# A change to a kernel

A Trainium2 kernel in raw Bass. Each change is traced through the code before it is run; then its result is given, and at the end why.

## The inputs

From the reference program:

~~~python
kernel_name = 'mk_xattn_seq_d1_seqx_r8_ac7d20'
_drawn_inputs = setup_inputs
def setup_inputs(seed: int=0):
    np.random.seed(seed)
    _w = jnp.asarray
    def _rec_inputs():
        import jax
        import jax.numpy as jnp
        _rk = jax.random.key(seed)
        x = -0.0002928 + 1 * jax.random.normal(jax.random.fold_in(_rk, 1), (16, 64, 256), jnp.float32)
        _lenS = 64 - jax.random.randint(jax.random.fold_in(_rk, 7), (16,), 0, max(1, 64 // 4) + 1, jnp.int32)
        _lenS2 = 64 - jax.random.randint(jax.random.fold_in(_rk, 8), (16,), 0, max(1, 64 // 4) + 1, jnp.int32)
        _ctx_2048P = jax.random.normal(jax.random.fold_in(_rk, 11), (16, 16, 256), jnp.float32)
        _ctx_2048c = jax.random.dirichlet(jax.random.fold_in(_rk, 511), 0.3 * jnp.ones((16,), jnp.float32), (16, 64))
        _ctx_2048t = jnp.einsum('bsk,bkd->bsd', _ctx_2048c, _ctx_2048P)
        _ctx_2048t = _ctx_2048t * jax.lax.rsqrt(jnp.mean(jnp.square(_ctx_2048t)) + 1e-12) * 0.953939
        ctx_2048 = -1.39393e-06 + 0.999914 * (_ctx_2048t + 0.3 * jax.random.normal(jax.random.fold_in(_rk, 611), (16, 64, 256), jnp.float32))
        return (x, ctx_2048)
    x, ctx_2048 = _rec_inputs()
    def _L0_xattn_setup():
        import jax, jax.numpy as jnp
        import numpy as np
        N, C, S, S2, H, CTX = (4, 64, 256, 256, 8, 64)
        EPS = 1e-05
        key = jax.random.key(seed)
        ks = jax.random.split(key, 6)
        sd = lambda fan: 1.0 / np.sqrt(fan)
        return {'input': jax.random.normal(ks[0], (N, C, S), jnp.float32), 'context': jax.random.normal(ks[1], (N, CTX, S2), jnp.float32), 'gamma': jnp.ones((C,), jnp.float32), 'beta': jnp.zeros((C,), jnp.float32), 'Wq': jax.random.normal(ks[2], (C * H, C), jnp.float32) * sd(C), 'bq': jnp.zeros((C * H,), jnp.float32), 'Wkv': jax.random.normal(ks[3], (C * H * 2, CTX), jnp.float32) * sd(CTX), 'bkv': jnp.zeros((C * H * 2,), jnp.float32), 'Wo': jax.random.normal(ks[4], (C, C * H), jnp.float32) * sd(C * H), 'bo': jnp.zeros((C,), jnp.float32)}
    _L0_xattn_all = _L0_xattn_setup()
    _L0_xattn_in = {k: v for k, v in _L0_xattn_all.items() if k in ('gamma', 'beta', 'Wq', 'bq', 'Wkv', 'bkv', 'Wo', 'bo')}
    del _L0_xattn_all
    return {'x': x, 'ctx_2048': ctx_2048, 'L0_xattn_gamma': _L0_xattn_in['gamma'], 'L0_xattn_beta': _L0_xattn_in['beta'], 'L0_xattn_Wq': _L0_xattn_in['Wq'], 'L0_xattn_bq': _L0_xattn_in['bq'], 'L0_xattn_Wkv': _L0_xattn_in['Wkv'], 'L0_xattn_bkv': _L0_xattn_in['bkv'], 'L0_xattn_Wo': _L0_xattn_in['Wo'], 'L0_xattn_bo': _L0_xattn_in['bo']}
def setup_inputs(seed=0):
    import zlib
    import numpy as np
    out = dict(_drawn_inputs(seed))
    spreads = {'L0_xattn_gamma': (1.0, 0.2),
     'L0_xattn_beta': (0.0, 0.1),
     'L0_xattn_bq': (0.0, 0.1),
     'L0_xattn_bkv': (0.0, 0.1),
     'L0_xattn_bo': (0.0, 0.1)}
    factors = {}
    for name, (base, spread) in spreads.items():
        noise = np.random.default_rng([zlib.crc32(name.encode()), seed]).standard_normal(out[name].shape)
        drawn = base * np.exp(spread * noise) if base else spread * noise
        out[name] = jnp.asarray(drawn.astype(out[name].dtype))
    for name, factor in factors.items():
        out[name] = (out[name] * factor).astype(out[name].dtype)
    return out
~~~

## The kernel

This version passes the check below. Parts that the changes do not touch are left out, as marked.

~~~python
import concourse.bass as bass
import concourse.mybir as mybir
from concourse.alu_op_type import AluOpType as ALU
from contextlib import ExitStack
N, C, S, H = 16, 64, 256, 8
P = 128
KT = S // P
PAIRS = H // 2
EPS = 1e-5
DIRECT = 2
T_EARLY = 6
T_AHEAD, MAX_AHEAD, AV_BEHIND = 14, 12, 3
CHUNK = 4
PIECES = ((0, 1), (1, 2), (2, 4), (4, 8), (8, 12), (12, 16))
U_TOP = 16384.0
U_W = C + 2
W_V, W_O, W_BV = 0, H * C, 2 * H * C
W_BO = W_BV + H
W_GAMMA, W_BETA = W_BO + 1, W_BO + 2
W_COLS = W_BETA + 1
def xattn_program(nc, x_in, x_tiles_in, ctx_in, ctx_flat_in, wq_in, wk_in, w_in, out):
    fp32, fp32r, fp16 = mybir.dt.float32, mybir.dt.float32r, mybir.dt.float16
    ACT = mybir.ActivationFunctionType
    X = mybir.AxisListType.X
    stack = ExitStack()
    with stack:
        def sb(name, shape, dt):
            return stack.enter_context(nc.sbuf_tensor(name, shape, dt))
        def ps(name, shape):
            return stack.enter_context(nc.psum_tensor(name, shape, fp32))
        def sem(name):
            return stack.enter_context(nc.semaphore(name))
# ... lines 33 to 53 left out
        b_sb = p_full[:, 0, :]
# ... lines 55 to 62 left out
        z_2 = sb("z_2", [P, KT, 2 * C], fp32)
        z_1 = sb("z_1", [P, KT, C], fp32)
# ... lines 65 to 79 left out
        tops = sb("tops", [P, 2], fp32)
# ... lines 81 to 85 left out
        ps_max = ps("ps_max", [P, 2, KT * S])
# ... lines 87 to 90 left out
        Z_W = C + 1
# ... lines 92 to 96 left out
        pool_xn, dve_ones = sem("pool_xn"), sem("dve_ones")
# ... lines 98 to 100 left out
        dve_tops, dve_bound, dve_scale, dve_bo, dve_uscale, pool_b, dve_alo = sem("dve_tops"), sem("dve_bound"), sem("dve_scale"), sem("dve_bo"), sem("dve_uscale"), sem("pool_b"), sem("dve_alo")
        act_table, act_root, act_ahi, act_xhi, act_b = sem("act_table"), sem("act_root"), sem("act_ahi"), sem("act_xhi"), sem("act_b")
        pe_mean, pe_var, pe_a, pe_bw, pe_tops, pe_bound = sem("pe_mean"), sem("pe_var"), sem("pe_a"), sem("pe_bw"), sem("pe_tops"), sem("pe_bound")
        dma_xseq = [sem(f"dma_xseq{b}") for b in range(2)]
        dma_cmax = [sem(f"dma_cmax{b}") for b in range(2)]
        dma_cseq = [sem(f"dma_cseq{b}") for b in range(2)]
        dma_negmax = [sem(f"dma_negmax{b}") for b in range(2)]
        dma_out = [sem(f"dma_out{b}") for b in range(2)]
        pe_t, pe_s1, pe_s2, pe_av = sem("pe_t"), sem("pe_s1"), sem("pe_s2"), sem("pe_av")
        pe_u, pe_mt, pe_y = sem("pe_u"), sem("pe_mt"), sem("pe_y")
        act_thi, act_phi, act_p = sem("act_thi"), sem("act_phi"), sem("act_p")
        dve_tlo, dve_max, dve_inv, dve_zn = sem("dve_tlo"), sem("dve_max"), sem("dve_inv"), sem("dve_zn")
        dve_ulo, dve_y = sem("dve_ulo"), sem("dve_y")
        act_uhi, act_mt = sem("act_uhi"), sem("act_mt")
        pool_plo, pool_z4, dve_z2, dve_z1 = sem("pool_plo"), sem("pool_z4"), sem("dve_z2"), sem("dve_z1")
        block = stack.enter_context(nc.Block())
        def need(eng, s, count):
            if not (isinstance(count, int) and count <= 0):
                eng.wait_ge(s, count)
        def at(n, h, shift):
            dn, head = divmod(h + shift, H)
            seq = n + dn
            if isinstance(seq, int) and not 0 <= seq < N:
                return None
            return seq, dn, head
        def peeled_step(n, h, at_n, at_h):
            return isinstance(n, int) and (n, h) == (at_n, at_h)
        def direct(m):
            return isinstance(m, int) and m < DIRECT
        def chunks_by(n, m):
            return N // CHUNK if n == FIRST - 1 else m // CHUNK + 1
        def pieces_by(n, m):
            return len(PIECES) if n == FIRST - 1 else next(p for p, (_, end) in enumerate(PIECES) if m < end) + 1
        def t_banks(turn):
            return 3 if isinstance(turn, int) and turn < T_EARLY else 1
        def t_bank(turn):
            return (ps_t[:], ps_z[:, 0], ps_z[:, 1])[turn % 3 if t_banks(turn) == 3 else 0]
        PREPARE_X = {(-1, 7): 3, (0, 5): 4, (1, 3): 5}
        FIRST, LAST = 2, 11
        def run(eng, step):
            for n in range(-3, FIRST):
                for h in range(H):
                    step(n, n // 2, n % 2, h)
            with eng.Fori(FIRST // 2, (LAST + 1) // 2) as pair:
                for par in range(2):
                    for h in range(H):
                        step(pair * 2 + par, pair, par, h)
            for n in range(LAST + 1, N + 2):
                for h in range(H):
                    step(n, n // 2, n % 2, h)
        def fills(half, par, dn):
            return half + (par + dn) // 2 + 1
        def chunk(c):
            return slice(c * CHUNK, (c + 1) * CHUNK)
        def load_ctx(eng, c):
            for part in range(2):
                eng.dma_start(ctx_raw[part * C:(part + 1) * C, chunk(c)], ctx_in[:, chunk(c), :]).then_inc(dma_c[c], 16)
        @block.sync
        def _(sp):
            for c in range(N // CHUNK):
                sp.dma_start(x_res[:, chunk(c), :], x_tiles_in[:, chunk(c), :]).then_inc(dma_xt[c], 16)
            sp.dma_start(x_raw[:, chunk(0), :], x_in[:, chunk(0), :]).then_inc(dma_x[0], 16)
            load_ctx(sp, 0)
            sp.dma_start(ctx_spread, ctx_flat_in).then_inc(dma_flat, 16)
            load_ctx(sp, 1)
            sp.dma_start(x_raw[:, CHUNK:N, :], x_in[:, CHUNK:N, :]).then_inc(dma_x[1], 16)
            for c in range(2, N // CHUNK):
                load_ctx(sp, c)
            x_from, x_to, c_from = x_all[:].bitcast(fp32), x_seq[:].bitcast(fp32), c_all[:].bitcast(fp32)
            c_to, c_max_to, rows_from = c_seq[:].bitcast(fp32), c_max[:].bitcast(fp32), neg_max_rows[:].bitcast(fp32)
            t_b_to = t_b[:].bitcast(fp32)
            def step(n, half, par, h):
                if h == 3 and (e := at(n, 0, -2 * H)):
                    m, dn, _ = e
                    need(sp, dve_y, m + 1)
                    sp.dma_start(out[:, bass.ds(m, 1), :], x_res[:, bass.ds(m, 1), :]).then_inc(dma_out[par], 16)
                if h == 1 and (e := at(n, 0, H)):
                    m, dn, _ = e
                    q = (par + dn) % 2
                    need(sp, pe_s2, (n - 1) * H + H)
                    if isinstance(n, int):
                        need(sp, pool_c_lo, chunks_by(n, m))
                    for slot, rows in ((0, P), (1, C)):
                        sp.dma_start(c_to[0:rows, q, slot:slot + 1, :], c_from[0:rows, bass.ds(m, 1), :]).then_inc(dma_cseq[q], 16)
                if h == 5 and (e := at(n, 0, 3 * H)) and not direct(e[0]):
                    m, dn, _ = e
                    q = (par + dn) % 2
                    need(sp, pe_t, (n + 1) * PAIRS + PAIRS)
                    need(sp, pe_s1, (n + 1) * H + H)
                    if isinstance(n, int):
                        need(sp, act_xhi, pieces_by(n, m))
                        need(sp, dve_xlo, pieces_by(n, m))
                        need(sp, pool_c_lo, chunks_by(n, m))
                    for slot, rows in ((0, P), (1, C)):
                        sp.dma_start(x_to[0:rows, q, slot:slot + 1, :], x_from[0:rows, bass.ds(m, 1), :]).then_inc(dma_xseq[q], 16)
                    sp.dma_start(c_max_to[:, q:q + 1, :], c_from[:, bass.ds(m, 1), :]).then_inc(dma_cmax[q], 16)
                if h == 6 and (e := at(n, 0, H)):
                    m, dn, _ = e
                    q = (par + dn) % 2
                    need(sp, act_mt, m + 1)
                    sp.dma_start(t_b_to[C:C + 1, q, :, :].rearrange("o h (t s) -> o (h t) s", t=KT),
                                 rows_from[:, q, :]).then_inc(dma_negmax[q], 16)
            run(sp, step)
            for b in range(2):
                sp.wait_ge(dma_out[b], 16 * (N // 2))
        @block.tensor
        def _(pe):
            mm = nc.tensor.matmul
            def products_a(bank):
                for h in range(bank * H // 2, (bank + 1) * H // 2):
                    col = h % (H // 2) * 2 * C
                    last = mm(ps_max[:, bank, col:col + 2 * C].rearrange("p (d c) -> p d c", d=2), wq_bq[:, h, :],
                              wk_sb[:, h:h + 1, :].broadcast_to([C, 2, C]), start=True, stop=True)
                last.then_inc(pe_a, 1)
            pe.wait_ge(dma_qk, 16 * 2)
            products_a(0)
            pe.wait_ge(pool_const, 4)
            pe.wait_ge(dve_stats, N)
            for a in range(2):
                last = mm(ps_m[:, a * N:(a + 1) * N], mean_w[:], stats[:, :, 1 + 3 * a], start=True, stop=True)
            last.then_inc(pe_mean, 1)
            products_a(1)
            pe.wait_ge(dve_q, 1)
            mm(ps_m[:, 64:64 + 2 * N], mean_w[:], dev2[:].rearrange("p n a -> p (n a)"), start=True, stop=True).then_inc(pe_var, 1)
            pe.wait_ge(dma_w, 16 * 2)
            for h in range(H):
                wo_h = w_sb[0:C, W_O + h * C:W_O + (h + 1) * C]
                for half in range(2):
                    rows = slice(half * C, (half + 1) * C)
                    mm(ps_sc[rows, 0, h * C:(h + 1) * C], w_sb[0:C, W_V + h * C:W_V + (h + 1) * C], wo_h, start=True, stop=True)
                    last = mm(ps_sc[rows, 1, 0:1], wo_h, w_sb[0:C, W_BV + h:W_BV + h + 1], start=(h == 0), stop=(h == H - 1))
            last.then_inc(pe_bw, 1)
            def step(n, half, par, h):
                if peeled_step(n, h, -2, 5):
                    pe.wait_ge(dve_tops, 2)
                    nc.tensor.transpose(ps_m[0:1, 0:P], tops[:, 0:1], ident[:])
                    nc.tensor.transpose(ps_m[0:1, P:2 * P], tops[:, 1:2], ident[:]).then_inc(pe_tops, 1)
                if peeled_step(n, h, -2, 7):
                    pe.wait_ge(dve_bound, 1)
                    mm(ps_m[:, S:S + 1], ones_row[:], u_bound[:], start=True, stop=True).then_inc(pe_bound, 1)
                if h % 2 == 0 and (e := at(n, h, T_AHEAD)):
                    m, dn, head = e
                    q, turn = (par + dn) % 2, m * PAIRS + head // 2
                    if direct(m):
# ... lines 245 to 295 left out
                if e := at(n, h, -AV_BEHIND):
# ... lines 297 to 303 left out
                    for qt in range(KT):
                        qs = slice(qt * P, (qt + 1) * P)
                        z0 = (qt * 2 + head % 2) * Z_W
                        for kt in range(KT):
                            u_h, u_l = u_hi[:, q, kt, head, 0:Z_W], u_lo[:, q, kt, head, :]
                            mm(ps_z[:, bank, z0:z0 + Z_W], p_hi[:, buf, kt, qs], u_h, start=(kt == 0), stop=False)
                            mm(ps_z[:, bank, z0:z0 + C], p_hi[:, buf, kt, qs], u_l, start=False, stop=False)
                            last = mm(ps_z[:, bank, z0:z0 + Z_W], p_lo[:, buf, kt, qs], u_h, start=False, stop=(kt == KT - 1))
                    last.then_inc(pe_av, 1)
                if h == 1 and (e := at(n, 0, -2 * H)):
                    m, dn, _ = e
                    need(pe, dve_z1, m + 1)
                    if at(n, 0, 0):
                        need(pe, dve_ulo, 2 * (n + 1))
                    nc.tensor.transpose(ps_m[:, 0:P], z_1[:].rearrange("p t c -> p (t c)"), ident[:]).then_inc(pe_y, 1)
                if h in (3, 7) and (e := at(n, 0, H)):
                    m, dn, _ = e
                    q, kt = (par + dn) % 2, h // 4
                    keys = slice(kt * P, (kt + 1) * P)
                    if kt == 0:
                        need(pe, dma_cseq[q], 32 * fills(half, par, dn))
                        if isinstance(m, int) and m == 0:
                            need(pe, pool_b, 3)
                        need(pe, dve_y, n - 1)
                    else:
                        need(pe, act_mt, n + 2)
                    mm(ps_m[:], c_seq[:, q, 0, keys], b_w[:, 0, :], start=True, stop=False)
                    mm(ps_m[:], c_seq[0:C, q, 1, keys], b_w[0:C, 1, :], start=False, stop=True).then_inc(pe_u, 1)
                if h == 5 and (e := at(n, 0, H)):
                    m, dn, _ = e
                    need(pe, dve_max, (m + 1) * H)
                    need(pe, dve_ulo, 2 * m + 1)
                    nc.tensor.transpose(ps_m[0:H * KT, 0:P], neg_max[:, (par + dn) % 2, :, :].rearrange("p h t -> p (h t)"),
                                        ident[:]).then_inc(pe_mt, 1)
            run(pe, step)
        @block.scalar
        def _(act):
            act.dma_start(wq_bq, wq_in).then_inc(dma_qk, 16)
            act.dma_start(wk_sb, wk_in).then_inc(dma_qk, 16)
            act.dma_start(w_sb[0:C, :], w_in).then_inc(dma_w, 16)
            act.dma_start(w_sb[C:P, W_BO:W_COLS], w_in[:, W_BO:W_COLS]).then_inc(dma_w, 16)
            act.wait_ge(pool_const, 3)
            nc.scalar.activation(warm[:], ones_row[:, 0:1], ACT.Sqrt).then_inc(act_table, 1)
            def a_high(bank):
                def hi(to, rows):
                    nc.scalar.activation(to[:, bank * H // 2:(bank + 1) * H // 2, :].rearrange("p h c -> p (h c)"), ps_max[rows, bank, :],
                                         ACT.Copy, scale=C ** -0.5).then_inc(act_ahi, 1)
                act.wait_ge(pe_a, bank + 1)
                hi(a_hi[0:C], slice(0, C))
                hi(a_lo[C:C + 1], slice(C, C + 1))
                hi(a_hi[C:P], slice(0, C))
            def x_high(p):
                first, end = PIECES[p]
                if first < CHUNK:
                    act.wait_ge(dve_xn, end)
                else:
                    act.wait_ge(pool_xn, end - CHUNK)
                piece = xn[:, p % 2, 0:end - first, :]
                if first < DIRECT:
                    for slot in range(2):
                        last = nc.scalar.activation(x_seq[0:C, first:end, slot, :], piece, ACT.Copy)
                else:
                    last = nc.scalar.activation(x_all[0:C, first:end, :], piece, ACT.Copy)
                last.then_inc(act_xhi, 1)
            act.wait_ge(pool_a0, 1)
            a_high(0)
            act.wait_ge(dve_var, 1)
            nc.scalar.activation(root[:], var[:], ACT.Sqrt).then_inc(act_root, 1)
            a_high(1)
            act.wait_ge(act_table, 1)
            nc.scalar.activation(warm[:], ones_row[:, 0:1], ACT.Exp).then_inc(act_table, 1)
            x_high(0)
            x_high(1)
            act.wait_ge(pe_bw, 1)
            nc.scalar.activation(b_sb, ps_sc[:, 0, :], ACT.Copy).then_inc(act_b, 1)
            x_high(2)
            def step(n, half, par, h):
                if (p := PREPARE_X.get((n, h)) if isinstance(n, int) else None):
                    x_high(p)
                if h % 2 == 0 and (e := at(n, h, T_AHEAD)):
                    m, dn, head = e
                    need(act, pe_t, m * PAIRS + head // 2 + 1)
                    need(act, pe_s2, (m - 2) * H + head + 2)
                    nc.scalar.activation(t_a[:, (par + dn) % 2, head:head + 2, :].rearrange("p h s -> p (h s)"),
                                         t_bank(m * PAIRS + head // 2), ACT.Copy).then_inc(act_thi, 1)
                if e := at(n, h, 0):
                    m, dn, head = e
                    buf = head % 4
                    scores = ps_sc[:, head % 2, :]
                    need(act, pe_s2, m * H + head + 1)
                    need(act, pe_av, m * H + head - 3)
                    nc.scalar.activation(p_hi[:, buf, :, :].rearrange("p t s -> p (t s)"), scores, ACT.Exp).then_inc(act_phi, 1)
                    need(act, pool_plo, m * H + head - 1)
                    nc.scalar.activation(p_full[:, head % 2, :], scores, ACT.Exp).then_inc(act_p, 1)
                if h in (3, 7) and (e := at(n, 0, H)):
                    m, dn, _ = e
                    q, kt = (par + dn) % 2, h // 4
                    need(act, pe_u, 2 * m + kt + 1)
                    need(act, pe_av, (n - 1) * H + H)
                    if isinstance(m, int):
                        need(act, pool_u1, 1)
                    nc.scalar.activation(u_hi[:, q, kt, :, 0:C], ps_m[:].rearrange("p (h c) -> p h c", h=H), ACT.Copy).then_inc(act_uhi, 1)
                if h == 5 and (e := at(n, 0, H)):
                    m, dn, _ = e
                    q = (par + dn) % 2
                    need(act, pe_mt, m + 1)
                    need(act, dma_negmax[q], 16 * (fills(half, par, dn) - 1))
                    nc.scalar.activation(neg_max_rows[:, q, :], ps_m[0:H * KT, 0:P], ACT.Copy).then_inc(act_mt, 1)
            run(act, step)
        @block.gpsimd
        def _(pool):
            nc.gpsimd.memset(ident[:], 0.0).then_inc(pool_const, 1)
            nc.gpsimd.memset(mean_w[:], 1.0 / (2 * P)).then_inc(pool_const, 1)
            nc.gpsimd.memset(ones_row[:], 1.0).then_inc(pool_const, 1)
            pool.wait_ge(pool_const, 3)
            nc.gpsimd.affine_select(out=ident[:], in_=ident[:], compare_op=ALU.not_equal, fill=1.0, base=0,
                                    pattern=[[-1, P]], channel_multiplier=1).then_inc(pool_const, 1)
            pool.wait_ge(pool_const, 4)
            nc.gpsimd.memset(a_lo[C:P].bitcast(fp32), 0.0).then_inc(pool_a0, 1)
            pool.wait_ge(pool_a0, 1)
            nc.gpsimd.memset(u_hi[:, :, :, :, C:U_W], 1.0).then_inc(pool_u1, 1)
            pool.wait_ge(pool_u1, 1)
            def split_ctx(c):
                pool.wait_ge(dma_c[c], 32)
                nc.gpsimd.tensor_scalar(c_all[:, chunk(c), :], ctx_raw[:, chunk(c), :], 1.0, 1.0, ALU.mult, ALU.mult).then_inc(pool_c_hi, 1)
                pool.wait_ge(pool_c_hi, c + 1)
                nc.gpsimd.tensor_tensor(c_all[C:P, chunk(c), :], ctx_raw[C:P, chunk(c), :], c_all[C:P, chunk(c), :].bitcast(fp32),
                                        ALU.subtract).then_inc(pool_c_lo, 1)
                pool.wait_ge(pool_c_lo, c + 1)
            def normalise(p):
                first, end = PIECES[p]
                pool.wait_ge(dma_x[1], 16)
                pool.wait_ge(dve_scale, 1)
                need(pool, act_xhi, p - 1)
                need(pool, dve_xlo, p - 1)
                for n in range(first, end):
                    nc.gpsimd.tensor_scalar(xn[:, p % 2, n - first, :], x_raw[:, n, :], xn_scale[0:C, n:n + 1], xn_shift[0:C, n:n + 1],
                                            ALU.mult, ALU.add).then_inc(pool_xn, 1)
                pool.wait_ge(pool_xn, end - CHUNK)
            split_ctx(0)
            split_ctx(1)
            normalise(3)
            pool.wait_ge(dve_uscale, 1)
            nc.gpsimd.tensor_scalar(b_sb, b_sb, 1.0, u_scale[:], ALU.mult, ALU.mult).then_inc(pool_b, 1)
            pool.wait_ge(pool_b, 1)
            nc.gpsimd.tensor_scalar(b_w[:, 0, :], b_sb, 1.0, 1.0, ALU.mult, ALU.mult).then_inc(pool_b, 1)
            pool.wait_ge(pool_b, 2)
            nc.gpsimd.tensor_tensor(b_w[0:C, 1, :], b_sb[0:C], b_w[0:C, 0, :].bitcast(fp32), ALU.subtract).then_inc(pool_b, 1)
            pool.wait_ge(pool_b, 3)
            split_ctx(2)
            split_ctx(3)
            pool.wait_ge(dve_bo, 1)
            nc.gpsimd.tensor_scalar(x_res[:], x_res[:], 1.0, bo2[:], ALU.mult, ALU.add).then_inc(pool_xb, 1)
            def step(n, half, par, h):
                if peeled_step(n, h, 0, 1):
                    normalise(4)
                if peeled_step(n, h, 0, 6):
                    normalise(5)
                if e := at(n, h, 0):
                    m, dn, head = e
                    buf = head % 4
                    need(pool, act_p, m * H + head + 1)
                    need(pool, pe_av, m * H + head - 3)
                    nc.gpsimd.tensor_tensor(p_lo[:, buf, :, :].rearrange("p t s -> p (t s)"), p_full[:, head % 2, :],
                                            p_hi[:, buf, :, :].rearrange("p t s -> p (t s)"), ALU.subtract).then_inc(pool_plo, 1)
                if h == 3 and (e := at(n, 0, -H)):
                    m, dn, _ = e
                    z = z_n[:, (par + dn) % 2, :, :]
                    need(pool, dve_zn, (m + 1) * PAIRS)
                    need(pool, dve_z2, m)
                    nc.gpsimd.tensor_tensor(z_4[:], z[:, :, 0:4 * C], z[:, :, 4 * C:8 * C], ALU.add).then_inc(pool_z4, 1)
            run(pool, step)
        @block.vector
        def _(dve):
            steps = [0]
            def chain(instruction):
                steps[0] += 1
                instruction.then_inc(dve_step, 1)
                dve.wait_ge(dve_step, steps[0])
            def normalise(p):
                first, end = PIECES[p]
                need(dve, act_xhi, p - 1)
                need(dve, dve_xlo, p - 1)
                for n in range(first, end):
                    nc.vector.tensor_scalar(xn[:, p % 2, n - first, :], x_raw[:, n, :], xn_scale[0:C, n:n + 1], xn_shift[0:C, n:n + 1],
                                            ALU.mult, ALU.add).then_inc(dve_xn, 1)
            def x_low(p):
                first, end = PIECES[p]
                dve.wait_ge(act_xhi, p + 1)
                to = x_seq[:, first:end, 0, :] if first < DIRECT else x_all[:, first:end, :]
                nc.vector.tensor_tensor(to[C:P], xn[:, p % 2, 0:end - first, :], to[0:C].bitcast(fp32), ALU.subtract).then_inc(dve_xlo, 1)
            def a_low(bank):
                dve.wait_ge(act_ahi, 3 * bank + 2)
                for to, hi in ((slice(0, C), a_hi[0:C]), (slice(C + 32, C + 33), a_lo[C:C + 1])):
                    heads = slice(bank * H // 2, (bank + 1) * H // 2)
                    nc.vector.scalar_tensor_tensor(out=a_lo[to, heads, :].rearrange("p h c -> p (h c)"), in0=ps_max[to, bank, :],
                                                   scalar=C ** -0.5, in1=hi[:, heads, :].bitcast(fp32).rearrange("p h c -> p (h c)"),
                                                   op0=ALU.mult, op1=ALU.subtract).then_inc(dve_alo, 1)
            nc.vector.memset(x_seq[C:P, :, 1, :].bitcast(fp32), 1.0).then_inc(dve_ones, 1)
            nc.vector.memset(c_seq[C:P, :, 1, :].bitcast(fp32), 1.0).then_inc(dve_ones, 1)
            for n in range(N):
                if n % CHUNK == 0:
                    dve.wait_ge(dma_xt[n // CHUNK], 16)
                nc.vector.bn_stats(stats[:, n, :], x_res[:, n, :]).then_inc(dve_stats, 1)
            dve.wait_ge(pe_mean, 1)
            chain(nc.vector.tensor_reduce(mu[:], ps_m[:, 0:2 * N].rearrange("p (a n) -> p n a", a=2), X, ALU.add))
            mu2 = mu[:].rearrange("p (n a) -> p n a", a=1).broadcast_to([P, N, 2])
            parts = stats[:].rearrange("p n (a k) -> p n a k", a=2)
            chain(nc.vector.tensor_tensor(dev[:], parts[:, :, :, 1], mu2, ALU.subtract))
            chain(nc.vector.tensor_tensor(dev2[:], dev[:], dev[:], ALU.mult))
            nc.vector.scalar_tensor_tensor(out=dev2[:], in0=parts[:, :, :, 2], scalar=2.0 / P, in1=dev2[:], op0=ALU.mult,
                                           op1=ALU.add).then_inc(dve_q, 1)
            dve.wait_ge(pe_var, 1)
            chain(nc.vector.tensor_reduce(var[:], ps_m[:, 64:64 + 2 * N].rearrange("p (n a) -> p n a", a=2), X, ALU.add))
            nc.vector.tensor_scalar_add(var[:], var[:], EPS).then_inc(dve_var, 1)
            dve.wait_ge(act_root, 1)
            chain(nc.vector.reciprocal(y0[:], root[:]))
            chain(nc.vector.tensor_tensor(y1[:], y0[:], y0[:], ALU.mult))
            chain(nc.vector.tensor_tensor(y1[:], y1[:], var[:], ALU.mult))
            chain(nc.vector.tensor_scalar(y2[:], y1[:], -0.5, 1.5, ALU.mult, ALU.add))
            chain(nc.vector.tensor_tensor(rstd[:], y0[:], y2[:], ALU.mult))
            dve.wait_ge(dma_w, 16 * 2)
            chain(nc.vector.tensor_scalar(xn_scale[0:C], rstd[0:C], w_sb[0:C, W_GAMMA:W_GAMMA + 1], None, ALU.mult))
            chain(nc.vector.tensor_tensor(xn_shift[0:C], mu[0:C], xn_scale[0:C], ALU.mult))
            nc.vector.tensor_scalar(xn_shift[0:C], xn_shift[0:C], -1.0, w_sb[0:C, W_BETA:W_BETA + 1], ALU.mult, ALU.add).then_inc(dve_scale, 1)
            dve.wait_ge(dve_scale, 1)
            dve.wait_ge(dma_x[0], 16)
            normalise(0)
            a_low(0)
            x_low(0)
            normalise(1)
            a_low(1)
            x_low(1)
            dve.wait_ge(dma_flat, 16)
            nc.vector.tensor_reduce(tops[:, 0:1], ctx_spread, X, ALU.max, apply_absolute_value=True).then_inc(dve_tops, 1)
            dve.wait_ge(act_b, 1)
            nc.vector.tensor_reduce(tops[:, 1:2], b_sb, X, ALU.max, apply_absolute_value=True).then_inc(dve_tops, 1)
            dve.wait_ge(pe_bw, 1)
            nc.vector.tensor_tensor(bo2[:], ps_sc[:, 1, 0:1], w_sb[:, W_BO:W_BO + 1], ALU.add).then_inc(dve_bo, 1)
            normalise(2)
            x_low(2)
            def step(n, half, par, h):
                if peeled_step(n, h, -2, 7):
                    dve.wait_ge(pe_tops, 1)
                    chain(nc.vector.tensor_reduce(top[:], ps_m[0:1, 0:2 * P].rearrange("p (a q) -> p a q", a=2), X, ALU.max))
                    nc.vector.tensor_tensor(u_bound[:], top[:, 0:1], top[:, 1:2], ALU.mult).then_inc(dve_bound, 1)
                if peeled_step(n, h, -1, 0):
                    dve.wait_ge(pe_bound, 1)
                    chain(nc.vector.tensor_scalar(u_unscale[:], ps_m[:, S:S + 1], C / U_TOP, 1e-30, ALU.mult, ALU.max))
                    nc.vector.reciprocal(u_scale[:], u_unscale[:]).then_inc(dve_uscale, 1)
                if (p := PREPARE_X.get((n, h)) if isinstance(n, int) else None):
                    x_low(p)
                if h % 2 == 0 and (e := at(n, h, T_AHEAD)):
                    m, dn, head = e
                    q = (par + dn) % 2
# ... lines 559 to 570 left out
                if e := at(n, h, MAX_AHEAD):
                    m, dn, head = e
                    need(dve, pe_s1, m * H + head + 1)
                    nc.vector.tensor_reduce(neg_max[:, (par + dn) % 2, head, :],
                                            ps_max[:, head % 2, :].rearrange("p (t s) -> p t s", t=KT), X, ALU.max,
                                            negate=True).then_inc(dve_max, 1)
                if e := z_step:
                    m, dn, head = e
                    need(dve, dve_inv, m * PAIRS + head // 2 + 1)
                    nc.vector.tensor_tensor(z_n[:, (par + dn) % 2, :, head // 2 * P:(head // 2 + 1) * P].rearrange("p t (k c) -> p t k c", k=2),
                                            sums[:, :, :, 0:C], inv.broadcast_to([P, KT, 2, C]), ALU.mult).then_inc(dve_zn, 1)
                if h == 5 and (e := at(n, 0, -H)):
                    m, dn, _ = e
                    need(dve, pool_z4, m + 1)
                    nc.vector.tensor_tensor(z_2[:], z_4[:, :, 0:2 * C], z_4[:, :, 2 * C:4 * C], ALU.add).then_inc(dve_z2, 1)
                if h == 7 and (e := at(n, 0, -H)):
                    m, dn, _ = e
                    need(dve, dve_z2, m + 1)
                    need(dve, pe_y, m)
                    nc.vector.tensor_tensor(z_1[:], z_2[:, :, 0:C], z_2[:, :, C:2 * C], ALU.add).then_inc(dve_z1, 1)
                if h == 1 and (e := at(n, 0, -2 * H)):
                    m, dn, _ = e
                    q = (par + dn) % 2
                    need(dve, pe_y, m + 1)
                    if isinstance(m, int):
                        need(dve, pool_xb, 1)
                    nc.vector.scalar_tensor_tensor(out=x_res[:, bass.ds(m, 1), :], in0=ps_m[:, 0:P].rearrange("p (o s) -> p o s", o=1),
                                                   scalar=u_unscale[:], in1=x_res[:, bass.ds(m, 1), :], op0=ALU.mult,
                                                   op1=ALU.add).then_inc(dve_y, 1)
                if h in (3, 7) and (e := at(n, 0, H)):
                    m, dn, _ = e
                    q, kt = (par + dn) % 2, h // 4
                    need(dve, act_uhi, 2 * m + kt + 1)
                    nc.vector.tensor_tensor(u_lo[:, q, kt, :, :], ps_m[:].rearrange("p (h c) -> p h c", h=H), u_hi[:, q, kt, :, 0:C],
                                            ALU.subtract).then_inc(dve_ulo, 1)
            run(dve, step)
def kernel(x, ctx_2048, L0_xattn_gamma, L0_xattn_beta, L0_xattn_Wq, L0_xattn_bq, L0_xattn_Wkv, L0_xattn_bkv, L0_xattn_Wo,
           L0_xattn_bo):
# ... lines 609 to 611 left out
    def heads(w):
        w = np.asarray(w).reshape(H, C, -1)
        return w.transpose(1, 0, 2).reshape(C, -1)
# ... lines 615 to 632 left out
    ins = [nc.dram_tensor(k, a.shape, mybir.dt.float32, kind="ExternalInput").ap() for k, a in arrays.items()]
    out = nc.dram_tensor("out", (P, N, P), mybir.dt.float32, kind="ExternalOutput").ap()
# ... lines 635 to 639 left out
~~~

## The check

Each version is built for the chip and then run in the instruction-level simulator with its race detector on. The run must end, and the outputs must be finite and agree with the reference within bounds. A version can fail by a data race, a semaphore race, a deadlock, NaN or inf, wrong values, a read of memory that it has not written, or a refusal by the build. The simulator fills memory that was never written with NaN and refuses most reads of bytes that still belong to an earlier tile.

## Change 1, to the kernel above

~~~diff
--- before.py
+++ after.py
@@ -112,7 +112,7 @@
         dve_tlo, dve_max, dve_inv, dve_zn = sem("dve_tlo"), sem("dve_max"), sem("dve_inv"), sem("dve_zn")
         dve_ulo, dve_y = sem("dve_ulo"), sem("dve_y")
         act_uhi, act_mt = sem("act_uhi"), sem("act_mt")
-        pool_plo, pool_z4, dve_z2, dve_z1 = sem("pool_plo"), sem("pool_z4"), sem("dve_z2"), sem("dve_z1")
+        pool_plo, pool_z4, dve_z2, pool_z1 = sem("pool_plo"), sem("pool_z4"), sem("dve_z2"), sem("pool_z1")
         block = stack.enter_context(nc.Block())
         def need(eng, s, count):
             if not (isinstance(count, int) and count <= 0):
@@ -135,7 +135,7 @@
             return 3 if isinstance(turn, int) and turn < T_EARLY else 1
         def t_bank(turn):
             return (ps_t[:], ps_z[:, 0], ps_z[:, 1])[turn % 3 if t_banks(turn) == 3 else 0]
-        PREPARE_X = {(-1, 7): 3, (0, 5): 4, (1, 3): 5}
+        PREPARE_X = {(-1, 1): 2, (0, 0): 3, (0, 5): 4, (1, 3): 5}
         FIRST, LAST = 2, 11
         def run(eng, step):
             for n in range(-3, FIRST):
@@ -148,6 +148,12 @@
             for n in range(LAST + 1, N + 2):
                 for h in range(H):
                     step(n, n // 2, n % 2, h)
+        def u_step(n, h):
+            if isinstance(n, int) and (n, h) in ((-1, 7), (0, 1)):
+                return 0, -n, n + 1
+            if h in (3, 7) and not (isinstance(n, int) and n < 0) and (e := at(n, 0, H)):
+                return e[0], 1, h // 4
+            return None
         def fills(half, par, dn):
             return half + (par + dn) // 2 + 1
         def chunk(c):
@@ -214,12 +220,12 @@
                 last.then_inc(pe_a, 1)
             pe.wait_ge(dma_qk, 16 * 2)
             products_a(0)
+            products_a(1)
             pe.wait_ge(pool_const, 4)
             pe.wait_ge(dve_stats, N)
             for a in range(2):
                 last = mm(ps_m[:, a * N:(a + 1) * N], mean_w[:], stats[:, :, 1 + 3 * a], start=True, stop=True)
             last.then_inc(pe_mean, 1)
-            products_a(1)
             pe.wait_ge(dve_q, 1)
             mm(ps_m[:, 64:64 + 2 * N], mean_w[:], dev2[:].rearrange("p n a -> p (n a)"), start=True, stop=True).then_inc(pe_var, 1)
             pe.wait_ge(dma_w, 16 * 2)
@@ -231,11 +237,11 @@
                     last = mm(ps_sc[rows, 1, 0:1], wo_h, w_sb[0:C, W_BV + h:W_BV + h + 1], start=(h == 0), stop=(h == H - 1))
             last.then_inc(pe_bw, 1)
             def step(n, half, par, h):
-                if peeled_step(n, h, -2, 5):
+                if peeled_step(n, h, -2, 7):
                     pe.wait_ge(dve_tops, 2)
                     nc.tensor.transpose(ps_m[0:1, 0:P], tops[:, 0:1], ident[:])
                     nc.tensor.transpose(ps_m[0:1, P:2 * P], tops[:, 1:2], ident[:]).then_inc(pe_tops, 1)
-                if peeled_step(n, h, -2, 7):
+                if peeled_step(n, h, -1, 2):
                     pe.wait_ge(dve_bound, 1)
                     mm(ps_m[:, S:S + 1], ones_row[:], u_bound[:], start=True, stop=True).then_inc(pe_bound, 1)
                 if h % 2 == 0 and (e := at(n, h, T_AHEAD)):
@@ -312,19 +318,27 @@
                     last.then_inc(pe_av, 1)
                 if h == 1 and (e := at(n, 0, -2 * H)):
                     m, dn, _ = e
-                    need(pe, dve_z1, m + 1)
+                    need(pe, pool_z1, m + 1)
                     if at(n, 0, 0):
                         need(pe, dve_ulo, 2 * (n + 1))
                     nc.tensor.transpose(ps_m[:, 0:P], z_1[:].rearrange("p t c -> p (t c)"), ident[:]).then_inc(pe_y, 1)
-                if h in (3, 7) and (e := at(n, 0, H)):
-                    m, dn, _ = e
-                    q, kt = (par + dn) % 2, h // 4
+                if e := u_step(n, h):
+                    m, dn, kt = e
+                    q = (par + dn) % 2
                     keys = slice(kt * P, (kt + 1) * P)
-                    if kt == 0:
+                    if isinstance(m, int) and m == 0:
+                        if kt == 0:
+                            need(pe, dma_cseq[q], 32)
+                            need(pe, pool_b, 3)
+                            need(pe, act_mt, 1)
+                        else:
+                            need(pe, dve_ulo, 1)
+                    elif kt == 0:
                         need(pe, dma_cseq[q], 32 * fills(half, par, dn))
-                        if isinstance(m, int) and m == 0:
-                            need(pe, pool_b, 3)
-                        need(pe, dve_y, n - 1)
+                        if isinstance(n, int) and n < 2:
+                            need(pe, dve_ulo, 2 * m)
+                        else:
+                            need(pe, dve_y, n - 1)
                     else:
                         need(pe, act_mt, n + 2)
                     mm(ps_m[:], c_seq[:, q, 0, keys], b_w[:, 0, :], start=True, stop=False)
@@ -332,7 +346,10 @@
                 if h == 5 and (e := at(n, 0, H)):
                     m, dn, _ = e
                     need(pe, dve_max, (m + 1) * H)
-                    need(pe, dve_ulo, 2 * m + 1)
+                    if isinstance(m, int) and m == 0:
+                        need(pe, dve_uscale, 1)
+                    else:
+                        need(pe, dve_ulo, 2 * m + 1)
                     nc.tensor.transpose(ps_m[0:H * KT, 0:P], neg_max[:, (par + dn) % 2, :, :].rearrange("p h t -> p (h t)"),
                                         ident[:]).then_inc(pe_mt, 1)
             run(pe, step)
@@ -354,10 +371,10 @@
                 hi(a_hi[C:P], slice(0, C))
             def x_high(p):
                 first, end = PIECES[p]
-                if first < CHUNK:
+                if first < DIRECT:
                     act.wait_ge(dve_xn, end)
                 else:
-                    act.wait_ge(pool_xn, end - CHUNK)
+                    act.wait_ge(pool_xn, end - DIRECT)
                 piece = xn[:, p % 2, 0:end - first, :]
                 if first < DIRECT:
                     for slot in range(2):
@@ -367,16 +384,15 @@
                 last.then_inc(act_xhi, 1)
             act.wait_ge(pool_a0, 1)
             a_high(0)
+            a_high(1)
             act.wait_ge(dve_var, 1)
             nc.scalar.activation(root[:], var[:], ACT.Sqrt).then_inc(act_root, 1)
-            a_high(1)
             act.wait_ge(act_table, 1)
             nc.scalar.activation(warm[:], ones_row[:, 0:1], ACT.Exp).then_inc(act_table, 1)
             x_high(0)
             x_high(1)
             act.wait_ge(pe_bw, 1)
             nc.scalar.activation(b_sb, ps_sc[:, 0, :], ACT.Copy).then_inc(act_b, 1)
-            x_high(2)
             def step(n, half, par, h):
                 if (p := PREPARE_X.get((n, h)) if isinstance(n, int) else None):
                     x_high(p)
@@ -395,11 +411,11 @@
                     nc.scalar.activation(p_hi[:, buf, :, :].rearrange("p t s -> p (t s)"), scores, ACT.Exp).then_inc(act_phi, 1)
                     need(act, pool_plo, m * H + head - 1)
                     nc.scalar.activation(p_full[:, head % 2, :], scores, ACT.Exp).then_inc(act_p, 1)
-                if h in (3, 7) and (e := at(n, 0, H)):
-                    m, dn, _ = e
-                    q, kt = (par + dn) % 2, h // 4
+                if e := u_step(n, h):
+                    m, dn, kt = e
+                    q = (par + dn) % 2
                     need(act, pe_u, 2 * m + kt + 1)
-                    need(act, pe_av, (n - 1) * H + H)
+                    need(act, pe_av, (m - 1) * H)
                     if isinstance(m, int):
                         need(act, pool_u1, 1)
                     nc.scalar.activation(u_hi[:, q, kt, :, 0:C], ps_m[:].rearrange("p (h c) -> p h c", h=H), ACT.Copy).then_inc(act_uhi, 1)
@@ -432,17 +448,17 @@
                 pool.wait_ge(pool_c_lo, c + 1)
             def normalise(p):
                 first, end = PIECES[p]
-                pool.wait_ge(dma_x[1], 16)
+                pool.wait_ge(dma_x[first // CHUNK > 0], 16)
                 pool.wait_ge(dve_scale, 1)
                 need(pool, act_xhi, p - 1)
                 need(pool, dve_xlo, p - 1)
                 for n in range(first, end):
                     nc.gpsimd.tensor_scalar(xn[:, p % 2, n - first, :], x_raw[:, n, :], xn_scale[0:C, n:n + 1], xn_shift[0:C, n:n + 1],
                                             ALU.mult, ALU.add).then_inc(pool_xn, 1)
-                pool.wait_ge(pool_xn, end - CHUNK)
+                pool.wait_ge(pool_xn, end - DIRECT)
             split_ctx(0)
+            normalise(2)
             split_ctx(1)
-            normalise(3)
             pool.wait_ge(dve_uscale, 1)
             nc.gpsimd.tensor_scalar(b_sb, b_sb, 1.0, u_scale[:], ALU.mult, ALU.mult).then_inc(pool_b, 1)
             pool.wait_ge(pool_b, 1)
@@ -450,6 +466,7 @@
             pool.wait_ge(pool_b, 2)
             nc.gpsimd.tensor_tensor(b_w[0:C, 1, :], b_sb[0:C], b_w[0:C, 0, :].bitcast(fp32), ALU.subtract).then_inc(pool_b, 1)
             pool.wait_ge(pool_b, 3)
+            normalise(3)
             split_ctx(2)
             split_ctx(3)
             pool.wait_ge(dve_bo, 1)
@@ -472,6 +489,11 @@
                     need(pool, dve_zn, (m + 1) * PAIRS)
                     need(pool, dve_z2, m)
                     nc.gpsimd.tensor_tensor(z_4[:], z[:, :, 0:4 * C], z[:, :, 4 * C:8 * C], ALU.add).then_inc(pool_z4, 1)
+                if h == 6 and (e := at(n, 0, -H)):
+                    m, dn, _ = e
+                    need(pool, dve_z2, m + 1)
+                    need(pool, pe_y, m)
+                    nc.gpsimd.tensor_tensor(z_1[:], z_2[:, :, 0:C], z_2[:, :, C:2 * C], ALU.add).then_inc(pool_z1, 1)
             run(pool, step)
         @block.vector
         def _(dve):
@@ -505,6 +527,7 @@
                 if n % CHUNK == 0:
                     dve.wait_ge(dma_xt[n // CHUNK], 16)
                 nc.vector.bn_stats(stats[:, n, :], x_res[:, n, :]).then_inc(dve_stats, 1)
+            a_low(0)
             dve.wait_ge(pe_mean, 1)
             chain(nc.vector.tensor_reduce(mu[:], ps_m[:, 0:2 * N].rearrange("p (a n) -> p n a", a=2), X, ALU.add))
             mu2 = mu[:].rearrange("p (n a) -> p n a", a=1).broadcast_to([P, N, 2])
@@ -513,6 +536,7 @@
             chain(nc.vector.tensor_tensor(dev2[:], dev[:], dev[:], ALU.mult))
             nc.vector.scalar_tensor_tensor(out=dev2[:], in0=parts[:, :, :, 2], scalar=2.0 / P, in1=dev2[:], op0=ALU.mult,
                                            op1=ALU.add).then_inc(dve_q, 1)
+            a_low(1)
             dve.wait_ge(pe_var, 1)
             chain(nc.vector.tensor_reduce(var[:], ps_m[:, 64:64 + 2 * N].rearrange("p (n a) -> p n a", a=2), X, ALU.add))
             nc.vector.tensor_scalar_add(var[:], var[:], EPS).then_inc(dve_var, 1)
@@ -529,25 +553,22 @@
             dve.wait_ge(dve_scale, 1)
             dve.wait_ge(dma_x[0], 16)
             normalise(0)
-            a_low(0)
+            normalise(1)
             x_low(0)
-            normalise(1)
-            a_low(1)
             x_low(1)
             dve.wait_ge(dma_flat, 16)
             nc.vector.tensor_reduce(tops[:, 0:1], ctx_spread, X, ALU.max, apply_absolute_value=True).then_inc(dve_tops, 1)
-            dve.wait_ge(act_b, 1)
-            nc.vector.tensor_reduce(tops[:, 1:2], b_sb, X, ALU.max, apply_absolute_value=True).then_inc(dve_tops, 1)
             dve.wait_ge(pe_bw, 1)
             nc.vector.tensor_tensor(bo2[:], ps_sc[:, 1, 0:1], w_sb[:, W_BO:W_BO + 1], ALU.add).then_inc(dve_bo, 1)
-            normalise(2)
-            x_low(2)
             def step(n, half, par, h):
-                if peeled_step(n, h, -2, 7):
+                if peeled_step(n, h, -2, 5):
+                    dve.wait_ge(act_b, 1)
+                    nc.vector.tensor_reduce(tops[:, 1:2], b_sb, X, ALU.max, apply_absolute_value=True).then_inc(dve_tops, 1)
+                if peeled_step(n, h, -1, 0):
                     dve.wait_ge(pe_tops, 1)
                     chain(nc.vector.tensor_reduce(top[:], ps_m[0:1, 0:2 * P].rearrange("p (a q) -> p a q", a=2), X, ALU.max))
                     nc.vector.tensor_tensor(u_bound[:], top[:, 0:1], top[:, 1:2], ALU.mult).then_inc(dve_bound, 1)
-                if peeled_step(n, h, -1, 0):
+                if peeled_step(n, h, -1, 3):
                     dve.wait_ge(pe_bound, 1)
                     chain(nc.vector.tensor_scalar(u_unscale[:], ps_m[:, S:S + 1], C / U_TOP, 1e-30, ALU.mult, ALU.max))
                     nc.vector.reciprocal(u_scale[:], u_unscale[:]).then_inc(dve_uscale, 1)
@@ -583,11 +604,6 @@
                     m, dn, _ = e
                     need(dve, pool_z4, m + 1)
                     nc.vector.tensor_tensor(z_2[:], z_4[:, :, 0:2 * C], z_4[:, :, 2 * C:4 * C], ALU.add).then_inc(dve_z2, 1)
-                if h == 7 and (e := at(n, 0, -H)):
-                    m, dn, _ = e
-                    need(dve, dve_z2, m + 1)
-                    need(dve, pe_y, m)
-                    nc.vector.tensor_tensor(z_1[:], z_2[:, :, 0:C], z_2[:, :, C:2 * C], ALU.add).then_inc(dve_z1, 1)
                 if h == 1 and (e := at(n, 0, -2 * H)):
                     m, dn, _ = e
                     q = (par + dn) % 2
@@ -597,9 +613,9 @@
                     nc.vector.scalar_tensor_tensor(out=x_res[:, bass.ds(m, 1), :], in0=ps_m[:, 0:P].rearrange("p (o s) -> p o s", o=1),
                                                    scalar=u_unscale[:], in1=x_res[:, bass.ds(m, 1), :], op0=ALU.mult,
                                                    op1=ALU.add).then_inc(dve_y, 1)
-                if h in (3, 7) and (e := at(n, 0, H)):
-                    m, dn, _ = e
-                    q, kt = (par + dn) % 2, h // 4
+                if e := u_step(n, h):
+                    m, dn, kt = e
+                    q = (par + dn) % 2
                     need(dve, act_uhi, 2 * m + kt + 1)
                     nc.vector.tensor_tensor(u_lo[:, q, kt, :, :], ps_m[:].rearrange("p (h c) -> p h c", h=H), u_hi[:, q, kt, :, 0:C],
                                             ALU.subtract).then_inc(dve_ulo, 1)
~~~

### Trace

1. Hunks in order.
- `dve_z1` renamed `pool_z1`.
- `PREPARE_X`: piece 2 at (-1,1), piece 3 at (0,0).
- New `u_step`: sequence 0 at (-1,7) kt 0 and (0,1) kt 1.
- PE prologue: `products_a(1)` ahead of the mean matmuls (`ps_max` bank 1, `pe_a`).
- PE: tops transposes to (-2,7), bound matmul to (-1,2), both in `ps_m`.
- PE: y transpose waits `pool_z1`; u matmuls get new waits (`act_mt`, `dve_ulo`).
- PE: first neg_max transpose waits `dve_uscale`.
- ACT `x_high`: thresholds by `DIRECT`, count `end - DIRECT`.
- ACT prologue: `a_high(1)` earlier, `x_high(2)` removed.
- ACT: u copy under `u_step`, `pe_av` count `(m - 1) * H`.
- Pool: `normalise(2)` added, `normalise(3)` after the `b_w` work, new `dma_x` index.
- Pool: `z_1` add at h == 6.
- DVE: `a_low` earlier; `tops[:, 1:2]` to (-2,5), bound to (-1,0), scale to (-1,3); `z_1` add removed; u_lo under `u_step`.

2. `u_step` by hand. (-1,7) gives m 0, dn 1, kt 0, q = (1+1)%2 = 0. (0,1) gives m 0, dn 0, kt 1, q 0. (-1,3) gives None. (0,3), (0,7) give m 1; in the loop m = n+1; n = 15 gives None. The total stays 32 increments of `pe_u`, `act_uhi`, `dve_ulo` in order 2m+kt+1. ACT's `(m - 1) * H` equals the old `(n - 1) * H + H` for m = n+1; for m = 0 it is negative and skipped.

3. `ps_m` users in the peeled steps. Tops transposes (-2,7) wait `dve_tops` 2, incremented after DVE's var reduce. The bound matmul (-1,2) waits `dve_bound` 1, after the `top` reduce. The neg_max transpose (-1,5) waits `dve_uscale` 1, which follows the chained read of `ps_m[:, S:S + 1]`. U (0,kt0) at (-1,7) waits `act_mt` 1. U (0,kt1) waits `dve_ulo` 1; (0,3) waits 2; (0,5) waits 3; (0,7) waits `act_mt` 2; (1,3) waits `dve_ulo` 4. Every overwrite follows its last reader.

4. `pool_xn` counts. Pool now makes 2, 4, 4, 4 increments for pieces 2 to 5: totals 2, 6, 10, 14, equal to `end - DIRECT` for end 4, 8, 12, 16. Piece 2 has `2 // 4 > 0` False, so it waits `dma_x[0]`, which loads chunk 0. `normalise(2)` overwrites `xn` slot 0 after `act_xhi` 1 and `dve_xlo` 1. `normalise(3)` waits both at 2. Piece 4 needs both at 3, given at (-1,1); piece 5 at Pool (0,6) needs 4, given at (0,0). These agree.

5. Does the later piece 2 starve a consumer? SP's h == 5 block at n = -1 has m = 2, needs `act_xhi` 3 and `dve_xlo` 3 (given at (-1,1)) and `pe_s1` 8. At n = 0, m = 3, also 3 pieces. At n = 1 it needs 6 pieces, given at (1,3). The T step for m = 2 comes at (0,2). No cycle shows: ACT (-1,1) waits `pool_xn` 2, which needs only prologue work.

6. Deadlock through Pool's prologue? Pool waits `dve_uscale` (DVE (-1,3)), which needs `pe_bound` (PE (-1,2)), `dve_bound` (DVE (-1,0)), `pe_tops` (PE (-2,7)), `dve_tops` 2 (DVE (-2,5)), `act_b`. SP at (-1,1) needs `pool_c_lo` 1, given by `split_ctx(0)`. ACT (0,0) `x_high(3)` waits `pool_xn` 6, after `pool_b` 3; nothing upstream needs ACT (0,0). The PE lines for T, s1 and s2 are partly left out.

7. `b_sb = p_full[:, 0, :]` aliases the probability buffer. Its readers are DVE's tops reduce, Pool's scaling of `b_sb` and Pool's `b_w` writes, ending at `pool_b` 3. ACT's first probability write to `p_full[:, 0, :]` is at (0,0); its `pool_plo` need is -1 and skipped. ACT at (-1,7) waits `pe_u` 1, and that matmul waited `pool_b` 3. `x_high(3)` at (0,0) also waits `pool_xn` 6, issued after `pool.wait_ge(pool_b, 3)`. Pool's scaling of `b_sb` follows `dve_uscale`, downstream of the tops reduce. Closed.

8. `a_low` earlier. `a_low(0)` waits `act_ahi` 2, `a_low(1)` waits 5. ACT's third copy `hi(a_hi[C:P], slice(0, C))` reads `ps_max[0:C, bank]` while DVE's `a_low` reads `ps_max[0:C, bank]` after only count `3 * bank + 2`. The Trainium skill, page PSUM — Partial Sum Buffer, states that two engines on one bank and quadrant collide, reads against reads included. Is the third copy ordered? Before the change, `a_low(0)` followed `act_root` 1, incremented after all of `a_high(0)`, so bank 0 was covered; `a_low(1)` followed `x_low(0)`, which waits `act_xhi` 1, issued after `a_high(1)`. Now `a_low(0)` stands before `pe_mean`, with only `act_ahi` ≥ 2 ahead of it. The third copy raises the count to 3 and DVE does not wait for it before `a_low(0)`. DVE reads `ps_max[0:64, 0, :]` and ACT reads the same partitions of the same bank unordered. The same holds for bank 1: `a_low(1)` waits 5, the sixth copy is unordered. `ps_max` is [P, 2, 512] fp32, one bank per index. This is an unordered same-bank pair.

9. The `z_1` move. Pool at (n,6), m = n-1, reads `z_2` after `dve_z2` m+1 and writes `z_1` after `pe_y` m; PE's transpose for m at (m+2,1) waits `pool_z1` m+1. Who orders the next write of `z_2`? DVE at (n+1,5) writes `z_2` for m+1 after `need(dve, pool_z4, m + 1)`, here count m+2, incremented by Pool at (n+1,3). That Pool instruction follows the `z_1` add in the queue. A second path exists: DVE at (n+1,1), for sequence (n+1)-2 = m, waits `pe_y` m+1, and that transpose waited `pool_z1` m+1. With m = 0: Pool add at (1,6), PE (2,1), DVE (2,1), DVE `z_2` write at (2,5). Closed by `need(dve, pe_y, m + 1)`. Last trip m = 15: Pool (16,6), PE (17,1), inside range(12,18).

10. New operand legality. The Pool add reads `z_2` and writes `z_1`, both SBUF fp32, shapes [128,2,64].

11. U for sequence 0 is later. The AV matmul for head 0 runs at (0,3) and needs `u_lo` kt 1, written after (0,1); its waits are in lines left out. ACT (0,1) and DVE (0,1) precede their (0,3) steps, so no cycle is visible.

12. `ps_max` bank reuse by s1 at (-2,4): its waits are left out; the earlier `a_low` precedes `dve_q`, which PE waits on, for bank 0, and `dve_var` for bank 1.

13. Weighing. Counts, aliasing and `z` ordering close. The open fault is step 8: DVE's `a_low` and ACT's third `hi` copy read one `ps_max` bank and quadrant with no ordering on any schedule, in the prologue, before anything else. Both accesses are reads, so the forecast depends on the bank conflict being counted for read pairs, which the PSUM page states as the hardware rule. The forecast is a data race as a PSUM bank conflict.

Verdict before the run: it fails with a data race (chance of passing: 40 in 100).

### Result

The version failed with a data race.

~~~text
PsumBankConflict: PSUM bank conflict (core 0): DVE READ(ps_max) and the earlier Activation READ(ps_max) both use PSUM bank 0, partitions 0-31, and nothing orders them: the earlier instruction is Activation instruction #8 and engine DVE is only synchronized with Activation instructions through #7.
Prior Instruction I-2228 : ACT Activation out=[dt.float32r@a_hi_set+65536:[[1024, 64], [1, 512]]] in=[dt.float32@ps_max_set:[[1024, 64], [1, 512]], 0, 0.125, 0] func=ActivationFunctionType.Copy  update:S[act_ahi]++1
Current Instruction I-3243 : DVE TensorScalarPtr wait:S[act_ahi]>=2 out=[dt.float32r@a_lo_set:[[1024, 64], [1, 512]]] in=[dt.float32@ps_max_set:[[1024, 64], [1, 512]], 0.125, dt.float32@a_hi_set:[[1024, 64], [1, 512]]] op0=AluOpType.mult reverse0=False op1=AluOpType.subtract reverse1=False apply_transpose=False is_tensor_scalar_addr=False is_scalar_tensor_tensor=True is_tensor_tensor_scan=False negate_second_output=False  update:S[dve_alo]++1
~~~

## Trying a fix

Step 8: the earlier reader, Activation instruction #8, is the third `hi` copy into `a_hi[C:P]`; DVE's `wait:S[act_ahi]>=2` synchronizes only through #7. The bank 0 wait must count 3, and bank 1's must count 6, so both banks share one edit.

~~~diff
--- before.py
+++ after.py
@@ -516,5 +516,5 @@
                 nc.vector.tensor_tensor(to[C:P], xn[:, p % 2, 0:end - first, :], to[0:C].bitcast(fp32), ALU.subtract).then_inc(dve_xlo, 1)
             def a_low(bank):
-                dve.wait_ge(act_ahi, 3 * bank + 2)
+                dve.wait_ge(act_ahi, 3 * bank + 3)
                 for to, hi in ((slice(0, C), a_hi[0:C]), (slice(C + 32, C + 33), a_lo[C:C + 1])):
                     heads = slice(bank * H // 2, (bank + 1) * H // 2)
~~~

Counts 3 and 6 put each `a_low` after all Activation reads of its `ps_max` bank. No cycle arises: the copies need only `pool_a0` and `pe_a`, and both `products_a` calls now precede the PE wait for statistics. Total increments of `act_ahi` stay 6. The remaining risk is a fault hidden behind this prologue stop, mainly in the moved `ps_m` steps or left-out AV and score waits, whose printed counterparts agree. Chance of passing: 85 in 100.

The patched version passed the check.

The run confirms that count 3 orders the reads of bank 0 and finds no further fault; it was not made on a chip. Bank 1's count of 6 was not tested alone. The patch cures the fault. The second `a_low` instruction reads partition 96, outside the third copy's quadrants, but it stands behind the first one in the queue, which needs the longer wait. By the code, and not run, another cure in place of the patch would be to leave the old counts and make ACT wait before each third copy for `dve_alo` 1 (bank 0) or 3 (bank 1).

## Why change 1 failed

The rule is that of the Trainium skill, page PSUM — Partial Sum Buffer: two engines may not touch one bank and quadrant at once, reads against reads included. Before the change, the waits on `act_root` and, through `x_low(0)`, on `act_xhi` 1 covered the short wait count.

A run on the chip would go wrong whenever the reads overlap: the page reports status 1004 and mostly wrong read data (not run here).

The trace in hindsight. Step 8 decided it, and the failing run settles step 13's doubt: read pairs are counted.

Step 12 shows no order for bank 1: `a_low(1)` does precede `dve_var`, but no printed PE line waits on `dve_var`; ACT does. PE's first printed wait on work after `a_low(1)` is `dve_tops` 2, at (-2,7), later than (-2,5), where DVE reduces s1 of head 1.

Steps 5, 6, 11 and 12 rested partly on left-out PE lines. The patched version differs from the failing one only in the `a_low` wait, so in the simulator those places raised no fault, and steps 3, 4, 7 and 9 hold. The trace named no second fault.

To carry over. When a PSUM access is moved earlier on its engine, list the waits it now precedes, and check that every access by another engine to that bank and quadrant is still ordered before or after it by some wait, reads included, not just the accesses whose output it consumes.
